# Macaron layer: token-shift feed-forward, causal attention over head pairs, feed-forward

A Trainium2 kernel in raw Bass, and a series of changes to it. Each change is traced through the code, then its result is given.

The kernel normalises 2048 tokens of 128 channels and applies a feed-forward block. It then runs causal attention over eight pairs of heads and ends with a second feed-forward block. Each pair is walked in 40 units: the tensor engine forms scores and weighted values, the scalar engine takes exponentials, the vector and GpSimd engines form the sums, and the sync queue moves operands by DMA. Row maxima are found ahead of use in 80 pieces per pair, and side tasks (projections, row-maximum transposes, sums, output products) are placed at fixed units by the tables SIDE and DVE_SIDE. In the eight banks of ps, scores rotate through 0 to 2, weighted values use 3 and 4, pieces use 5 and 6 (the first pair's early pieces also 0 and 1), and most side tasks use 7. Every engine runs its own instruction stream, and only counting semaphores order one against another.

## The inputs

The reference program's inputs, by name, type and shape:

~~~text
L0_attn_x_q: float32 [1, 2048, 128]
L0_attn_w_q: float32 [16, 64, 128]
L0_attn_w_k: float32 [16, 64, 128]
L0_attn_w_v: float32 [16, 64, 128]
L0_attn_w_o: float32 [1024, 128]
L0_ffn_W_r: float32 [128, 128]
L0_ffn_W_k: float32 [128, 128]
L0_ffn_W_v: float32 [128, 128]
L0_ffn_mu_r: float32 [128]
L0_ffn_mu_k: float32 [128]
~~~

## The kernel

This version passes the check below. Parts that the changes do not touch are left out, as marked.

~~~python
import numpy as np
import concourse.bass as bass
from concourse import mybir
from contextlib import ExitStack
C = 128
T = 2048
H = 16
D = 64
PAIRS = H // 2
CH = 512
NC = T // CH
TB = 128
BPC = CH // TB
NT = T // TB
EPS = 1e-5
SCALE = D ** -0.5
POOL_FROM = 320
UNITS = [(c, j, max(0, j - BPC * c) * TB) for c in range(NC) for j in range(BPC * (c + 1))]
NU = len(UNITS)
LAST = [UNITS.index((c, BPC * (c + 1) - 1, CH - TB)) for c in range(NC)]
PIECES = [(c, b, a, k) for c in range(NC) for b in range(BPC) for a in range(2) for k in range(c + 1)]
NM = len(PIECES)
LEAD = 42
NP = 4
ST_RING = 3
KH, KL, QH, QL = range(4)
PROJ, MROW, SUMS, OUTP, RECIP, NORM = "proj", "mrow", "sums", "outp", "recip", "norm"
SIDE = {1: (SUMS, -1, 3, 0), 4: (MROW, 0, 2, 0), 5: (PROJ, 1, 0, 0), 7: (PROJ, 1, 0, 1),
        8: (PROJ, 1, 0, 2), 9: (OUTP, -1, 3, 0), 10: (SUMS, 0, 0, 0), 11: (PROJ, 1, 1, 0),
        13: (PROJ, 1, 1, 1), 14: (PROJ, 1, 1, 2), 15: (OUTP, 0, 0, 0), 16: (SUMS, 0, 1, 0),
        17: (PROJ, 1, 2, 0), 19: (PROJ, 1, 2, 1), 20: (MROW, 0, 3, 0), 21: (PROJ, 1, 2, 2),
        22: (OUTP, 0, 1, 0), 24: (MROW, 1, 0, 0), 25: (SUMS, 0, 2, 0), 31: (OUTP, 0, 2, 0),
        32: (MROW, 1, 1, 0), 33: (PROJ, 1, 3, 0), 35: (PROJ, 1, 3, 1), 36: (PROJ, 1, 3, 2)}
DVE_SIDE = {3: (RECIP, -1, 3, 0), 7: (NORM, -1, 3, 0), 12: (RECIP, 0, 0, 0), 14: (NORM, 0, 0, 0),
            18: (RECIP, 0, 1, 0), 21: (NORM, 0, 1, 0), 27: (RECIP, 0, 2, 0), 30: (NORM, 0, 2, 0)}
MAXIMA = {3: (2, 0), 19: (3, 0), 23: (0, 1), 31: (1, 1)}
LEAD_0 = 24
SIDE_0 = {u: s for u, s in SIDE.items() if s[1] >= 0 and s[:3] != (MROW, 0, 2)}
SIDE_0.update({0: (PROJ, 0, 3, 0), 1: (PROJ, 0, 3, 1), 2: (PROJ, 0, 3, 2), 9: (MROW, 0, 2, 0)})
MAXIMA_0 = {8: (2, 0), 19: (3, 0), 23: (0, 1), 31: (1, 1)}
def slots_of(p, steps, first=None):
    if p.i is None and p.n == 0:
        return first or {u: s for u, s in steps.items() if s[1] >= 0}
    if p.i is None:
        return {u: s for u, s in steps.items() if s[1] < 1}
    return steps
def pieces_in(p, u):
    def before(u):
        return min(LEAD_0 + 3 * u, LEAD + 2 * u) if p.i is None and p.n == 0 else LEAD + 2 * u
    return [(p, g) if g < NM else (p.ahead(1), g - NM) for g in range(before(u), before(u + 1))
            if g < NM or p.i is not None or p.n == 0]
PE_START = [("mean", 0), ("mean", 1), ("mean", 2), ("mean", 3), ("var", 0), ("var", 1), ("spread", 0),
            ("var", 2), ("spread", 1), ("var", 3), ("spread", 2), ("spread", 3), ("mixed", 0),
            ("mixed", 1), ("value", 0), ("mixed", 2), ("value", 1), ("mean", 4), ("mixed", 3),
            ("value", 2), ("mean", 5), ("var", 4), ("value", 3), ("spread", 4), ("var", 5),
            ("mean", 6), ("spread", 5), ("proj", 0, 0), ("var", 6), ("mean", 7), ("proj", 0, 1),
            ("spread", 6), ("var", 7), ("spread", 7), ("proj", 0, 2), ("proj", 1, 0), ("proj", 1, 1),
            ("proj", 1, 2), ("proj", 2, 0), ("max", 0, 4), ("proj", 2, 1), ("max", 4, 8),
            ("proj", 2, 2), ("max", 8, 12), ("mrow", 0), ("max", 12, 24), ("mrow", 1)]
ACT_START = [("square", 0), ("square", 1), ("square", 2), ("square", 3), ("deviation", 0),
             ("deviation", 1), ("deviation", 2), ("previous", 0), ("deviation", 3), ("previous", 1),
             ("weights",), ("nonlinear", 0), ("previous", 2), ("nonlinear", 1), ("previous", 3),
             ("nonlinear", 2), ("square", 4), ("nonlinear", 3), ("deviation", 4), ("square", 5),
             ("high", 0), ("deviation", 5), ("square", 6), ("proj", 0, 0), ("deviation", 6),
             ("high", 1), ("square", 7), ("proj", 0, 1), ("deviation", 7), ("high", 2),
             ("high", 3), ("proj", 0, 2), ("proj", 1, 0), ("proj", 1, 1), ("proj", 1, 2),
             ("proj", 2, 0), ("proj", 2, 1), ("proj", 2, 2), ("mrow", 0), ("mrow", 1)]
DVE_START = [("center", 0), ("center", 1), ("center", 2), ("center", 3), ("inverse", 0),
             ("inverse", 1), ("scale", 0), ("inverse", 2), ("scale", 1), ("mix", 0), ("inverse", 3),
             ("scale", 2), ("mix", 1), ("scale", 3), ("weights",), ("mix", 2), ("update", 0),
             ("mix", 3), ("update", 1), ("center", 4), ("update", 2), ("center", 5), ("inverse", 4),
             ("update", 3), ("scale", 4), ("inverse", 5), ("center", 6), ("low", 0), ("scale", 5),
             ("inverse", 6), ("proj", 0, 0), ("center", 7), ("low", 1), ("proj", 0, 1), ("scale", 6),
             ("inverse", 7), ("scale", 7), ("low", 2), ("low", 3), ("proj", 1, 0),
             ("proj", 1, 1), ("proj", 2, 0), ("max", 0, 4), ("proj", 2, 1), ("max", 4, 8),
             ("neg", 0), ("max", 8, 24), ("neg", 1)]
HALF = CH // 2
PE_LAST = [("mean", 0), ("mean", 1), ("var", 0), ("var", 1), ("spread", 0), ("spread", 1),
           ("mixed", 0), ("mixed", 1), ("value", 0), ("value", 1)]
ACT_LAST = [("square", 0), ("square", 1), ("deviation", 0), ("deviation", 1), ("previous", 0),
            ("previous", 1), ("nonlinear", 0), ("nonlinear", 1)]
DVE_LAST = [("center", 0), ("center", 1), ("inverse", 0), ("inverse", 1), ("scale", 0), ("scale", 1),
            ("mix", 0), ("mix", 1), ("update", 0), ("update", 1)]
END_FIRST = {0: 19, 1: 25, 2: 32}
PE_END = {0: ("mean",), 1: ("var",), 2: ("spread",), 4: ("mixed",), 5: ("value",)}
ACT_END = {1: ("deviation",), 4: ("gate",)}
DVE_END = {0: ("center", "square"), 1: ("inverse",), 2: ("scale", "previous", "mix"),
           4: ("relu2",), 5: ("update",)}
def end_steps(steps, u):
    return [(name, c) for c, u0 in END_FIRST.items() for name in steps.get(u - u0, ())]
class Pair:
    def __init__(self, n, i=None, eng=None, bases=None):
        self.n, self.i, self.eng, self.bases = n, i, eng, bases
    def ahead(self, k):
        return Pair(self.n + k, self.i, self.eng, self.bases)
    def parity(self):
        return self.n % 2
    def count(self, sem, per_pair, index, each=1):
        fixed = (per_pair * self.n + index + 1) * each
        if self.i is None:
            return fixed
        if sem.name not in self.bases:
            self.bases[sem.name] = self.eng.snap(self.i * (2 * per_pair * each))
        return self.bases[sem.name] + fixed
def wait(eng, sem, pair, per_pair, index, each=1):
    n = pair.count(sem, per_pair, index, each)
    if not (isinstance(n, int) and n <= 0):
        eng.wait_ge(sem, n)
def over_pairs(nc, eng, body):
    body(Pair(0))
    with eng.Fori(0, (PAIRS - 2) // 2) as i:
        bases = {}
        body(Pair(1, i, eng, bases))
        body(Pair(2, i, eng, bases))
    body(Pair(PAIRS - 1))
def macaron_kernel(nc, x_t, w_qkv, w_o, w_r, w_k, w_v, mu_r, mu_k, out_t):
    f32, f32r, bf16 = mybir.dt.float32, mybir.dt.float32r, mybir.dt.bfloat16
    ALU, ACT, AX = mybir.AluOpType, mybir.ActivationFunctionType, mybir.AxisListType
    ctx = ExitStack()
    with ctx:
        def sb(name, shape, dt=f32):
            return ctx.enter_context(nc.sbuf_tensor(name, shape, dt))
        def sem(name):
            return ctx.enter_context(nc.semaphore(name))
# ... lines 125 to 145 left out
        most = sb("most", [128, 2, 8, NC])
        neg = sb("neg", [128, 2, 8])
        mrow = sb("mrow", [8, 128], f32r)
        rinv = sb("rinv", [128, 3 * NT + BPC])
# ... lines 150 to 165 left out
        def piece_of(flat, n):
            return flat[:, n * CH:(n + 1) * CH]
        def span(i):
            if i < 3 * NC - 1:
                return chunk(i % NC), slice(0, CH)
            h = i - (3 * NC - 1)
            return (slice((NC - 1) * CH + h * HALF, (NC - 1) * CH + (h + 1) * HALF),
                    slice(h * HALF, (h + 1) * HALF))
        def norm_of(i):
            return i if i < NC else i + NC
        def xc(i):
            return piece_of(pflat, i % NC) if i < 2 * NC else piece_of(hflat, 0)
        def sq(i):
            return piece_of(pflat, 4 + i % 2) if i < 2 * NC else piece_of(hflat, 1)
        def mixed(i, n):
            if i >= NC:
                return piece_of(hflat, 2 + n)
            return piece_of(pflat, 6 + n) if i % 2 == 0 else (lrow, yraw)[n][:, :]
        def gate_of(i):
            return piece_of(aflat, i % 2) if i < NC else piece_of(lflat, 0)
        def act_of(i):
            return piece_of(aflat, 2 + i % 2) if i < NC else piece_of(lflat, 1)
        def relu_of(i):
            return rb[:, :] if i < NC else piece_of(lflat, 3)
        def gated(i):
            return yn[:, :] if i < NC else piece_of(lflat, 2)
        ps = ctx.enter_context(nc.psum_tensor("ps", [128, 8, CH], f32))
        misc = ps[:, 7, :]
        def bank_of(kind, p, c, k):
            early = kind == PROJ and p.i is None and p.n == 0 and c < NC - 1
            return ps[:, 4, :] if early and (3 * c + k) % 2 else misc
        def max_bank(p, g):
            early = p.i is None and p.n == 0 and g < LEAD_0
            return ((5, 6, 0, 1)[g % 4], 4) if early else (5 + g % 2, 2)
        def norm_bank(i):
            return i % NC if i < 2 * NC else 5 if i < 3 * NC else 0
        def mix_bank(i, n):
            return 4 + n if i < NC else 6 - n if i < 2 * NC else 1 - n
        def value_bank(i):
            return 6 if i < 2 * NC else 1
# ... lines 206 to 225 left out
        def chunk(c):
            return slice(c * CH, (c + 1) * CH)
        def slot_of(u):
            return u % NP
        def st_bank(tile):
            return tile % ST_RING
        @block.sync
        def _(sp):
# ... lines 234 to 242 left out
            def operands(p, c):
                s, par = c % 2, p.parity()
                wait(sp, s_hv, p, 12, 3 * c + 1)
                wait(sp, s_lo, p, 8, 2 * c + 1)
                wait(sp, s_st, p.ahead(-2), 2 * NU, 2 * NU - 1)
                wait(sp, s_st, p.ahead(-1), 2 * NU, 2 * LAST[c] + 1)
                key, query = par * NC + c, 2 * NC + c
                both = slice(key, query + 1, query - key)
                for a in range(2):
                    rows = slice(D * a, D * a + D)
                    for to, k_from, q_from in ((terms1[0:D], KH, QH), (terms1[D:128], KL, QH),
                                               (terms2[0:D], KH, QL)):
                        sp.dma_start(to[:, both, a, :].bitcast(f32),
                                     split[rows, s, k_from:q_from + 1:q_from - k_from, :].bitcast(f32))\
                            .then_inc(d_a[c], 16)
            def row_max(p, c):
                wait(sp, s_mr, p, NC, c)
                sp.dma_start(terms2[64:65, 2 * NC + c, :, :].rearrange("o a t -> o (a t)")
                             .rearrange("o (r t) -> o r t", t=TB).bitcast(f32),
                             mrow[:, :].bitcast(f32)).then_inc(d_m, 16)
            def spread(p, c):
                wait(sp, s_lr, p, NC, c)
                wait(sp, s_rc, p, NC, c - 1)
                for a in range(2):
                    sp.dma_start(rcol[D * a:D * a + D, :], lrow[D * a:D * a + 1, :]
                                 .rearrange("o (r t) -> o r t", t=8)).then_inc(d_l, 16)
                wait(sp, s_rc, p, NC, c)
                wait(sp, d_b, p, NC, c - 1, 32)
                sp.dma_start(irow[:, :].rearrange("o (r t) -> o r t", t=8), icol[:, :]).then_inc(d_i, 16)
                wait(sp, d_i, p, NC, c, 16)
                wait(sp, s_yn, p, NC, c - 1)
                for a in range(2):
                    sp.dma_start(rb[D * a:D * a + D, :], irow[0:1, a * CH:(a + 1) * CH]
                                 .unsqueeze(1).to_broadcast([1, D, CH])).then_inc(d_b, 16)
# ... lines 277 to 280 left out
            sp.dma_start(w_raw[:, :], w_qkv[1]).then_inc(d_w, 16)
            row_max(zero, 0)
            operands(zero, 2)
            row_max(zero, 1)
            operands(zero, 3)
            def body(p):
                more = p.i is not None or p.n < PAIRS - 1
                nxt = p.ahead(1)
                if more:
                    first = 1 + p.n if p.i is None else p.i * 2 + (1 + p.n)
                if more and p.n:
                    wait(sp, s_wl, p, 1, 0)
                    sp.dma_start(w_raw[:, :], w_qkv[bass.ds(first, 1), :, :].rearrange("o c n -> (o c) n"))\
                        .then_inc(d_w, 16)
                if p.n:
                    spread(p.ahead(-1), 3)
                if p.n:
                    row_max(p, 2)
                if more:
                    operands(nxt, 0)
                if not p.n:
                    row_max(p, 2)
                if more:
                    wait(sp, s_op, p.ahead(-1), NC, NC - 1)
                    sp.dma_start(wo[:, nxt.parity(), :],
                                 w_o.rearrange("(n r) c -> n r c", r=128)[bass.ds(first, 1), :, :]
                                 .rearrange("o r c -> (o r) c")).then_inc(d_wo, 16)
                spread(p, 0)
                if more:
                    operands(nxt, 1)
                spread(p, 1)
                row_max(p, 3)
                if more:
                    operands(nxt, 2)
                    row_max(nxt, 0)
                spread(p, 2)
                if more:
                    row_max(nxt, 1)
                    operands(nxt, 3)
            over_pairs(nc, sp, body)
            for i in range(2 * NC, 3 * NC + 1):
                xs, _ = span(i)
                sp.wait_ge(f_x, i - NC + 1)
                sp.dma_start(out_t[:, xs], x[:, xs]).then_inc(d_out, 16)
            sp.wait_ge(d_out, 16 * (NC + 1))
        @block.tensor
        def _(pe):
            def normal(step, i):
                xs, own = span(i)
                blocks = (own.stop - own.start) // TB
                if step == "mean":
                    if i < NC:
                        pe.wait_ge(d_in[i], 16)
                    elif i < 2 * NC:
                        pe.wait_ge(f_x, i - NC + 1)
                    else:
                        pe.wait_ge(s_xa, NC * (PAIRS - 1) + i - 2 * NC + 1)
                        if i == 2 * NC:
                            pe.wait_ge(s_rd, NM * PAIRS)
                        else:
                            pe.wait_ge(f_x, min(i - NC, 2 * NC - 1))
                    pe.matmul(ps[:, norm_bank(i), own], mean_w[:, :], x[:, xs],
                              start=True, stop=True).then_inc(l_mean, 1)
                elif step == "var":
                    pe.wait_ge(l_sq, i + 1)
                    for b in range(own.start // TB, own.start // TB + blocks):
# ... lines 347 to 359 left out
            def feed_forward(step, i):
# ... lines 361 to 368 left out
                else:
                    pe.wait_ge(f_ka, i + 1)
                    if i >= NC:
                        pe.wait_ge(f_r, i + 1)
                    elif i:
                        pe.wait_ge(f_g, i)
                    pe.matmul(ps[:, value_bank(i), own], wf[:, 2, :], act_of(i)[:, own], start=True, stop=True)\
                        .then_inc(f_v, 1)
            tasks = []
            def bank_free(bank):
                before = [t for t in tasks if bank_of(*t).offset == bank.offset]
                if before:
                    tasks.remove(before[0])
                    kind, p, c, k = before[0]
                    if kind == PROJ:
                        if k < 2:
                            wait(pe, s_lo, p, 8, 2 * c + k)
                        else:
                            wait(pe, s_hv, p, 12, 3 * c + 2)
                    else:
                        wait(pe, {MROW: s_mr, SUMS: s_lr, OUTP: s_xa}[kind], p, NC, c)
            def task(kind, p, c, k):
                bank = bank_of(kind, p, c, k)
                bank_free(bank)
                tasks.append((kind, p, c, k))
                if kind == PROJ:
                    if p.i is None and p.n == 0 and k == 0:
                        pe.wait_ge(l_hi, c + 1)
                        pe.wait_ge(l_lo, c + 1)
                    if c == 0 and k == 0:
                        wait(pe, s_wl, p, 1, 0)
                    if k < 2:
                        for n, (w, xx) in enumerate(((wh, xh), (wl, xh), (wh, xl))):
                            mm = pe.matmul(bank[:, :], w[:, k * 128:(k + 1) * 128], xx[:, chunk(c)],
                                           start=n == 0, stop=n == 2)
                    else:
                        for b in range(BPC):
                            t = BPC * c + b
                            for n, (w, xx) in enumerate(((wh, xh), (wl, xh), (wh, xl))):
                                mm = pe.matmul(bank[:, b * TB:(b + 1) * TB], xx[:, t * TB:(t + 1) * TB],
                                               w[:, 256:384], start=n == 0, stop=n == 2)
                    mm.then_inc(s_pj, 1)
                elif kind == MROW:
                    wait(pe, s_nm, p, NC, c)
                    pe.transpose(misc[0:8, 0:128], neg[:, c % 2, :], ident[:, :]).then_inc(s_mt, 1)
                elif kind == SUMS:
                    wait(pe, s_ac, p, NU, LAST[c])
                    wait(pe, s_pa, p, NU, LAST[c])
                    for a in range(2):
                        mm = pe.matmul(misc[D * a:D * a + D, :], ones[:, :], part[:, c % 2, a, :],
                                       start=True, stop=True)
                    mm.then_inc(s_sum, 1)
                else:
                    wait(pe, s_yn, p, NC, c)
                    wait(pe, d_wo, p, 1, 0, 16)
                    pe.matmul(misc[:, :], wo[:, p.parity(), :], yn[:, :], start=True, stop=True)\
                        .then_inc(s_op, 1)
            def piece(p, g):
                c, b, a, k = PIECES[g]
                number, back = max_bank(p, g)
                wait(pe, s_rd, p, NM, g - back)
                if (b, a, k) == (0, 0, 0):
                    wait(pe, d_a[c], p, 1, 0, 96)
                width = CH if k < c else (b + 1) * TB
                bank = ps[:, number, :]
                mm = pe.matmul(bank[:, 0:width], terms1[:, 2 * NC + c, a, b * TB:(b + 1) * TB],
                               terms1[:, p.parity() * NC + k, a, 0:width], start=True, stop=k < c)
                if k == c:
                    mm = pe.matmul(bank[:, width - TB:width], identb[:, :], above[:, :],
                                   start=False, stop=True)
                mm.then_inc(s_mx, 1)
            def scores(p, u, a):
                c, j, off = UNITS[u]
                n = 2 * u + a
                if j == 0 and a == 0:
                    wait(pe, d_m, p, NC, c, 16)
                wait(pe, s_ex, p, 2 * NU, n - ST_RING if n >= ST_RING else n - 2)
                bank = ps[:, st_bank(n), :]
                blk = slice(j % BPC * TB, (j % BPC + 1) * TB)
                pe.matmul(bank[:, off:CH], terms1[:, p.parity() * NC + j // BPC, a, blk],
                          terms1[:, 2 * NC + c, a, off:CH], start=True, stop=False)
                pe.matmul(bank[:, off:CH], terms2[:, p.parity() * NC + j // BPC, a, blk],
                          terms2[:, 2 * NC + c, a, off:CH], start=False, stop=True).then_inc(s_st, 1)
            def weighted(p, u):
                c, j, off = UNITS[u]
                if j == 0:
                    wait(pe, s_yr, p, NC, c - 2)
                    wait(pe, s_hv, p, 12, 3 * c + 2)
                wait(pe, s_ex, p, 2 * NU, 2 * u + 1)
                if j >= BPC * c:
                    wait(pe, s_mk, p, NT, BPC * c + j % BPC)
                for a in range(2):
                    mm = pe.matmul(ps[D * a:D * a + D, 3 + c % 2, off:CH],
                                   vals[:, p.parity() * NT + j, D * a:D * a + D],
                                   prob[:, slot_of(u), a, off:CH],
                                   start=j == 0, stop=u == LAST[c])
                mm.then_inc(s_pv, 1)
            zero = Pair(0)
            pe.wait_ge(s_set, 5)
            for what, *rest in PE_START:
                if what in ("mean", "var", "spread"):
                    normal(what, rest[0])
                elif what in ("mixed", "value"):
                    if rest[0] == 0 and what == "mixed":
                        pe.wait_ge(d_c, 48)
                    feed_forward(what, rest[0])
                elif what == "max":
                    if rest[0] == 0:
                        pe.wait_ge(f_x, NC)
                    for g in range(*rest):
                        piece(zero, g)
                elif what == "proj":
                    task(PROJ, zero, *rest)
                else:
                    task(MROW, zero, rest[0], 0)
            pe.wait_ge(s_set, 6)
            def end_step(step, c):
                if step in ("mixed", "value"):
                    feed_forward(step, NC + c)
                else:
                    normal(step, 2 * NC + c)
            def body(p):
                more = p.i is not None or p.n < PAIRS - 1
                side = slots_of(p, SIDE, SIDE_0)
                for u in range(NU):
                    pieces = pieces_in(p, u)
                    scores(p, u, 0)
                    for ahead, g in pieces[:1]:
                        piece(ahead, g)
                    scores(p, u, 1)
                    if u:
                        weighted(p, u - 1)
                    elif p.n > 0:
                        weighted(p.ahead(-1), NU - 1)
                    for ahead, g in pieces[1:]:
                        piece(ahead, g)
                    if u in side:
                        kind, k, c, n = side[u]
                        task(kind, p.ahead(k), c, n)
                    if not more:
                        for step, c in end_steps(PE_END, u):
                            end_step(step, c)
                if more:
                    tasks.clear()
                    kind, k, c, n = SIDE[max(SIDE)]
                    tasks.append((kind, p.ahead(k), c, n))
            over_pairs(nc, pe, body)
            last = Pair(PAIRS - 1)
            weighted(last, NU - 1)
            task(SUMS, last, NC - 1, 0)
            for h in range(2):
                pe.wait_ge(s_yn, NC * PAIRS + h)
                own = slice(h * HALF, (h + 1) * HALF)
                pe.matmul(ps[:, 2 + h, own], wo[:, last.parity(), :], yn[:, own], start=True, stop=True)\
                    .then_inc(s_op, 1)
            for step, h in PE_LAST:
                end_step(step, NC - 1 + h)
        @block.scalar
        def _(act):
            def step(what, i):
                is_norm = what in ("square", "deviation")
                xs, own = span(i if is_norm else norm_of(i))
                if what == "square":
                    act.wait_ge(l_xc, i + 1)
                    if i >= 2:
                        act.wait_ge(l_var, i - 1 if i < 2 * NC else 3 * NC - 1)
                    act.activation(sq(i)[:, own], xc(i)[:, own], ACT.Square).then_inc(l_sq, 1)
                elif what == "deviation":
                    act.wait_ge(l_var, i + 1)
                    n = (own.stop - own.start) // TB
                    act.activation(rinv[:, BPC * i:BPC * i + n],
                                   ps[:, norm_bank(i), own.start:own.start + n], ACT.Sqrt,
                                   bias=eps[:, 0:1]).then_inc(l_std, 1)
                elif what == "high":
                    act.wait_ge(l_xn, NC + i + 1)
                    act.activation(xh[:, xs], xn[:, 1 + xs.start:1 + xs.stop], ACT.Copy)\
                        .then_inc(l_hi, 1)
                elif what == "previous":
                    act.wait_ge(s_omu, 1)
                    act.wait_ge(l_xn, norm_of(i) + 1)
                    if i >= 2:
                        act.wait_ge(f_z, 2 * (i - 1 if i < NC else 2 * NC - 1))
                    for n in range(2):
                        act.activation(mixed(i, n)[:, own], xn[:, xs], ACT.Copy,
                                       scale=omu[:, n:n + 1]).then_inc(f_t, 1)
                elif what == "gate":
                    act.wait_ge(f_z, 2 * i + 1)
                    if i >= 2:
# ... lines 557 to 570 left out
            def split_weights(p):
                wait(act, d_w, p, 1, 0, 16)
                wait(act, s_pj, p.ahead(-1), 12, 11)
                act.activation(wh[:, :], w_raw[:, :], ACT.Copy).then_inc(s_wh, 1)
            def task(kind, p, c, k):
                bank = bank_of(kind, p, c, k)
                if kind == PROJ:
                    wait(act, s_pj, p, 12, 3 * c + k)
                    if k < 2:
                        if k == 0:
                            if c >= 2:
                                wait(act, d_a[c - 2], p, 1, 0, 96)
                            else:
                                wait(act, d_a[c + 2], p.ahead(-1), 1, 0, 96)
                        act.activation(split[:, c % 2, (QH, KH)[k], :], bank[:, :], ACT.Copy).then_inc(s_hv, 1)
                    else:
                        wait(act, s_pv, p.ahead(-2), NU, NU - 1)
                        v0 = p.parity() * NT + BPC * c
                        act.activation(vals[:, v0:v0 + BPC, :].rearrange("p b c -> p (b c)"), bank[:, :],
                                       ACT.Copy).then_inc(s_hv, 1)
                elif kind == MROW:
                    wait(act, s_mt, p, NC, c)
                    wait(act, d_m, p, NC, c - 1, 16)
                    act.activation(mrow[:, :], misc[0:8, 0:128], ACT.Copy).then_inc(s_mr, 1)
                elif kind == SUMS:
                    wait(act, s_sum, p, NC, c)
                    wait(act, d_l, p, NC, c - 1, 32)
                    act.activation(lrow[:, :], misc[:, :], ACT.Copy).then_inc(s_lr, 1)
                    wait(act, s_pv, p, NU, LAST[c])
                    wait(act, s_yn, p, NC, c - 1)
                    act.activation(yraw[:, :], ps[:, 3 + c % 2, :], ACT.Copy).then_inc(s_yr, 1)
# ... lines 602 to 613 left out
            def body(p):
                more = p.i is not None or p.n < PAIRS - 1
                side = slots_of(p, SIDE, SIDE_0)
                for u in range(NU):
                    c, j, off = UNITS[u]
                    wait(act, s_pv, p, NU, u - NP)
                    wait(act, s_ac, p, NU, u - NP)
                    wait(act, s_pa, p, NU, u - NP)
                    for a in range(2):
                        wait(act, s_st, p, 2 * NU, 2 * u + a)
                        act.activation(prob[:, slot_of(u), a, off:CH], ps[:, st_bank(2 * u + a), off:CH],
                                       ACT.Exp, scale=SCALE).then_inc(s_ex, 1)
# ... lines 626 to 640 left out
        def _(dve):
            def step(what, i):
# ... lines 643 to 672 left out
                elif what == "previous":
                    dve.wait_ge(l_xn, norm_of(i) + 1)
                    for n in range(2):
                        dve.tensor_scalar(mixed(i, n)[:, own], xn[:, xs], omu[:, n:n + 1],
                                          None, ALU.mult).then_inc(f_t, 1)
                elif what == "mix":
                    for n in range(2):
# ... lines 680 to 702 left out
            def split_weights(p):
                wait(dve, s_wh, p, 1, 0)
                wait(dve, s_pj, p.ahead(-1), 12, 11)
                dve.tensor_tensor(wl[:, :], w_raw[:, :], wh[:, :].bitcast(f32), ALU.subtract)\
                    .then_inc(s_wl, 1)
            def task(kind, p, c, k):
                if kind == PROJ and k < 2:
                    wait(dve, s_hv, p, 12, 3 * c + k)
                    if k == 0:
                        if c >= 2:
                            wait(dve, d_a[c - 2], p, 1, 0, 96)
                        else:
                            wait(dve, d_a[c + 2], p.ahead(-1), 1, 0, 96)
                    dve.tensor_tensor(split[:, c % 2, (QL, KL)[k], :], bank_of(kind, p, c, k)[:, :],
                                      split[:, c % 2, (QH, KH)[k], :].bitcast(f32),
                                      ALU.subtract).then_inc(s_lo, 1)
                elif kind == RECIP:
                    wait(dve, d_l, p, NC, c, 32)
                    wait(dve, d_i, p, NC, c - 1, 16)
                    dve.reciprocal(icol[:, :], rcol[:, :]).then_inc(s_rc, 1)
                elif kind == NORM:
                    wait(dve, d_b, p, NC, c, 32)
                    wait(dve, s_yr, p, NC, c)
                    wait(dve, s_op, p, NC, c - 1)
                    dve.tensor_tensor(yn[:, :], yraw[:, :], rb[:, :], ALU.mult).then_inc(s_yn, 1)
                elif kind == OUTP:
                    wait(dve, s_op, p, NC, c)
                    wait(dve, s_xa, p, NC, c - NC)
                    dve.tensor_tensor(x[:, chunk(c)], x[:, chunk(c)], misc[:, :], ALU.add).then_inc(s_xa, 1)
            def piece(p, g):
                c, b, a, k = PIECES[g]
                width = CH if k < c else (b + 1) * TB
                wait(dve, s_mx, p, NM, g)
                dve.tensor_reduce(most[:, c % 2, 4 * a + b, k:k + 1], ps[:, max_bank(p, g)[0], 0:width], AX.X,
                                  ALU.max).then_inc(s_rd, 1)
            def maxima(p, c):
                wait(dve, s_rd, p, NM, max(g for g in range(NM) if PIECES[g][0] == c))
                wait(dve, s_mt, p, NC, c - 2)
                dve.tensor_reduce(neg[:, c % 2, :], most[:, c % 2, :, 0:c + 1], AX.X, ALU.max,
                                  negate=True).then_inc(s_nm, 1)
            def sums(p, u):
                c, j, off = UNITS[u]
                if j == 0 or u == LAST[c]:
                    return
                s, s0 = slot_of(u), slot_of(u - 1)
                wait(dve, s_ex, p, 2 * NU, 2 * u + 1)
                if j >= BPC * c:
                    wait(dve, s_mk, p, NT, BPC * c + j % BPC)
                if j == 1:
                    wait(dve, s_sum, p, NC, c - 2)
                    if off:
                        dve.tensor_copy(part[:, c % 2, :, 0:off], prob[:, s0, :, 0:off])
                    dve.tensor_tensor(part[:, c % 2, :, off:POOL_FROM], prob[:, s0, :, off:POOL_FROM],
                                      prob[:, s, :, off:POOL_FROM], ALU.add).then_inc(s_ac, 2)
                else:
                    wait(dve, s_ac, p, NU, u - 1)
                    dve.tensor_tensor(part[:, c % 2, :, off:POOL_FROM], part[:, c % 2, :, off:POOL_FROM],
                                      prob[:, s, :, off:POOL_FROM], ALU.add)\
                        .then_inc(s_ac, 2 if u == LAST[c] - 1 else 1)
# ... lines 762 to 765 left out
            for what, *rest in DVE_START:
                if what == "weights":
                    split_weights(zero)
                elif what == "max":
                    for g in range(*rest):
                        piece(zero, g)
                elif what == "neg":
                    maxima(zero, rest[0])
                elif what == "proj":
                    task(PROJ, zero, *rest)
                else:
                    step(what, rest[0])
# ... lines 778 to 781 left out
            def end_step(what, c):
                norm = what in ("center", "square", "inverse", "scale")
                step(what, (2 * NC if norm else NC) + c)
            def side(p, u, more):
                for steps in (slots_of(p, SIDE, SIDE_0), slots_of(p, DVE_SIDE)):
                    if u in steps:
                        kind, k, c, n = steps[u]
                        task(kind, p.ahead(k), c, n)
                if u in slots_of(p, MAXIMA, MAXIMA_0):
                    c, k = slots_of(p, MAXIMA, MAXIMA_0)[u]
                    maxima(p.ahead(k), c)
                if u == 4 and more:
                    split_weights(p.ahead(1))
                if not more:
                    for what, c in end_steps(DVE_END, u):
                        end_step(what, c)
            def body(p):
                more = p.i is not None or p.n < PAIRS - 1
                for u in range(NU):
                    pieces = pieces_in(p, u)
                    for ahead, g in pieces[:1]:
                        piece(ahead, g)
                    if u:
                        side(p, u - 1, more)
                        sums(p, u - 1)
                    for ahead, g in pieces[1:]:
                        piece(ahead, g)
                sums(p, NU - 1)
                side(p, NU - 1, more)
            over_pairs(nc, dve, body)
            last = Pair(PAIRS - 1)
            c = NC - 1
            halves = [slice(h * HALF, (h + 1) * HALF) for h in range(2)]
            wait(dve, s_sum, last, NC, c)
            wait(dve, s_pv, last, NU, NU - 1)
            wait(dve, s_op, last, NC, c - 1)
            for h, own in enumerate(halves):
                dve.reciprocal(rb[:, own], misc[:, own]).then_inc(s_rc, 1)
                wait(dve, s_rc, last, NC, c + h)
                dve.tensor_tensor(yn[:, own], ps[:, 3 + c % 2, own], rb[:, own], ALU.mult)\
                    .then_inc(s_yn, 1)
            for h, own in enumerate(halves):
                xs, _ = span(3 * NC - 1 + h)
                wait(dve, s_op, last, NC, c + h)
                dve.tensor_tensor(x[:, xs], x[:, xs], ps[:, 2 + h, own], ALU.add).then_inc(s_xa, 1)
            for what, h in DVE_LAST:
                end_step(what, c + h)
        @block.gpsimd
        def _(pool):
# ... lines 831 to 844 left out
            def body(p):
                for u in range(NU):
                    c, j, off = UNITS[u]
                    s, s0 = slot_of(u), slot_of(u - 1)
                    lo = max(off, POOL_FROM)
                    if j >= BPC * c:
                        wait(pool, s_ex, p, 2 * NU, 2 * u + 1)
                        pool.tensor_tensor(gate[:, u:u + 1], ones[:, 0:1], ones[:, 0:1], ALU.add)
                        diag = prob[:, s, :, off:off + TB]
# ... lines 854 to 856 left out
                    if j == 0:
                        continue
                    wait(pool, s_ex, p, 2 * NU, 2 * u + 1)
                    if j >= BPC * c:
                        wait(pool, s_mk, p, NT, BPC * c + j % BPC)
# ... lines 862 to 865 left out
                    else:
                        wait(pool, s_pa, p, NU, u - 1)
                        pool.tensor_tensor(part[:, c % 2, :, lo:CH], part[:, c % 2, :, lo:CH],
                                           prob[:, s, :, lo:CH], ALU.add).then_inc(s_pa, 1)
            over_pairs(nc, pool, body)
def kernel(**inputs):
# ... lines 872 to 874 left out
    def a(name):
        return np.asarray(inputs["L0_" + name])
    def pairs(w):
        return w.reshape(PAIRS, 2 * D, C).transpose(0, 2, 1)
# ... lines 879 to 887 left out
    args = [nc.dram_tensor(k, v.shape, _mybir.dt.from_np(v.dtype), kind="ExternalInput").ap()
            for k, v in arrays.items()]
    args.append(nc.dram_tensor("out_t", (C, T), _mybir.dt.float32, kind="ExternalOutput").ap())
# ... lines 891 to 895 left out
~~~

## The check

Each version is built for the chip and then run in the instruction-level simulator with its race detector on. The run must end, and the outputs must be finite and agree with the reference within bounds. A version can fail by a data race (a PSUM bank conflict among them), a semaphore race, a deadlock, NaN or inf, wrong values, a read of memory that it has not written, or a refusal by the build. The simulator fills memory that was never written with NaN and refuses most reads of bytes that still belong to an earlier tile.

## Change 1, to the kernel above

~~~diff
--- before.py
+++ after.py
@@ -34,7 +34,7 @@
 DVE_SIDE = {3: (RECIP, -1, 3, 0), 7: (NORM, -1, 3, 0), 12: (RECIP, 0, 0, 0), 14: (NORM, 0, 0, 0),
             18: (RECIP, 0, 1, 0), 21: (NORM, 0, 1, 0), 27: (RECIP, 0, 2, 0), 30: (NORM, 0, 2, 0)}
 MAXIMA = {3: (2, 0), 19: (3, 0), 23: (0, 1), 31: (1, 1)}
-LEAD_0 = 24
+LEAD_0 = 28
 SIDE_0 = {u: s for u, s in SIDE.items() if s[1] >= 0 and s[:3] != (MROW, 0, 2)}
 SIDE_0.update({0: (PROJ, 0, 3, 0), 1: (PROJ, 0, 3, 1), 2: (PROJ, 0, 3, 2), 9: (MROW, 0, 2, 0)})
 MAXIMA_0 = {8: (2, 0), 19: (3, 0), 23: (0, 1), 31: (1, 1)}
@@ -56,7 +56,7 @@
             ("mean", 6), ("spread", 5), ("proj", 0, 0), ("var", 6), ("mean", 7), ("proj", 0, 1),
             ("spread", 6), ("var", 7), ("spread", 7), ("proj", 0, 2), ("proj", 1, 0), ("proj", 1, 1),
             ("proj", 1, 2), ("proj", 2, 0), ("max", 0, 4), ("proj", 2, 1), ("max", 4, 8),
-            ("proj", 2, 2), ("max", 8, 12), ("mrow", 0), ("max", 12, 24), ("mrow", 1)]
+            ("proj", 2, 2), ("max", 8, 12), ("mrow", 0), ("max", 12, 28), ("mrow", 1)]
 ACT_START = [("square", 0), ("square", 1), ("square", 2), ("square", 3), ("deviation", 0),
              ("deviation", 1), ("deviation", 2), ("previous", 0), ("deviation", 3), ("previous", 1),
              ("weights",), ("nonlinear", 0), ("previous", 2), ("nonlinear", 1), ("previous", 3),
@@ -73,7 +73,7 @@
              ("inverse", 6), ("proj", 0, 0), ("center", 7), ("low", 1), ("proj", 0, 1), ("scale", 6),
              ("inverse", 7), ("scale", 7), ("low", 2), ("low", 3), ("proj", 1, 0),
              ("proj", 1, 1), ("proj", 2, 0), ("max", 0, 4), ("proj", 2, 1), ("max", 4, 8),
-             ("neg", 0), ("max", 8, 24), ("neg", 1)]
+             ("neg", 0), ("max", 8, 24), ("neg", 1), ("max", 24, 28)]
 HALF = CH // 2
 PE_LAST = [("mean", 0), ("mean", 1), ("var", 0), ("var", 1), ("spread", 0), ("spread", 1),
            ("mixed", 0), ("mixed", 1), ("value", 0), ("value", 1)]
@@ -440,6 +440,8 @@
             def scores(p, u, a):
                 c, j, off = UNITS[u]
                 n = 2 * u + a
+                if p.i is None and p.n == 0 and n < ST_RING:
+                    wait(pe, s_rd, p, NM, LEAD_0 - 1)
                 if j == 0 and a == 0:
                     wait(pe, d_m, p, NC, c, 16)
                 wait(pe, s_ex, p, 2 * NU, n - ST_RING if n >= ST_RING else n - 2)
~~~

The change raises LEAD_0 to 28, extends the "max" entries of both start lists, and makes the first pair's first three scores wait on s_rd. Two things are to be checked: whether the new s_rd wait covers every early piece in the banks that those scores overwrite, and whether the tensor engine can reach pieces 24 to 27 with d_a[2] and s_rd satisfied.

With LEAD_0 at 28, `max_bank` puts pieces 24 to 27 in banks 5, 6, 0 and 1, and `st_bank` sends scores 0, 1 and 2 to banks 0, 1 and 2. `wait(pe, s_rd, p, NM, LEAD_0 - 1)` is a wait for 27 + 1 = 28. The vector engine reads pieces in index order and adds one each, so 28 means that pieces 26 and 27 are read too. Later pieces use banks 5 and 6 only; piece 28 waits for s_rd >= 27, which covers piece 24 in bank 5.

Piece 24 waits for d_a[2] >= 96, six DMAs of 16 in `operands(zero, 2)`. Ahead of it, `row_max(zero, 0)` needs s_mr >= 1, which follows ("mrow", 0), and PE_START has that before ("max", 12, 28). s_hv >= 8 and s_lo >= 6 come from projections issued earlier still.

Pieces 24 to 27 wait for s_rd of 21 to 24, supplied by ("max", 8, 24). ("neg", 1) waits only for s_rd >= 24, so ("max", 24, 28) then brings s_rd to 28 without any score.

Verdict: it passes the check.

Result: the version passed the check.

## Change 2, to the kernel above

~~~diff
--- before.py
+++ after.py
@@ -44,6 +44,8 @@
     if p.i is None:
         return {u: s for u, s in steps.items() if s[1] < 1}
     return steps
+def split_slot(p):
+    return 4 if p.i is None and p.n == 0 else 2
 def pieces_in(p, u):
     def before(u):
         return min(LEAD_0 + 3 * u, LEAD + 2 * u) if p.i is None and p.n == 0 else LEAD + 2 * u
@@ -312,9 +314,9 @@
                 row_max(p, 3)
                 if more:
                     operands(nxt, 2)
-                    row_max(nxt, 0)
                 spread(p, 2)
                 if more:
+                    row_max(nxt, 0)
                     row_max(nxt, 1)
                     operands(nxt, 3)
             over_pairs(nc, sp, body)
@@ -496,12 +498,14 @@
                     for ahead, g in pieces[:1]:
                         piece(ahead, g)
                     scores(p, u, 1)
-                    if u:
-                        weighted(p, u - 1)
-                    elif p.n > 0:
-                        weighted(p.ahead(-1), NU - 1)
                     for ahead, g in pieces[1:]:
                         piece(ahead, g)
+                    if u % 2 == 0:
+                        for back in (2, 1):
+                            if u:
+                                weighted(p, u - back)
+                            elif p.n > 0:
+                                weighted(p.ahead(-1), NU - back)
                     if u in side:
                         kind, k, c, n = side[u]
                         task(kind, p.ahead(k), c, n)
@@ -514,6 +518,7 @@
                     tasks.append((kind, p.ahead(k), c, n))
             over_pairs(nc, pe, body)
             last = Pair(PAIRS - 1)
+            weighted(last, NU - 2)
             weighted(last, NU - 1)
             task(SUMS, last, NC - 1, 0)
             for h in range(2):
~~~

The change issues weighted in twos at even units, after the pieces, with two calls left after the loop; it also moves row_max(nxt, 0) behind spread(p, 2) and adds a function split_slot. Two things are to be checked: whether s_pv still advances in time for the scalar engine to reuse prob slots, and whether the reordered sync queue lets d_m and the spread semaphores advance without a cycle.

At each even unit u the tensor engine issues `weighted` for u - 2 and u - 1. Unit 0 takes 38 and 39 of the previous pair, and the two calls after the loop take those of the last, so s_pv gains 40 per pair and ends at 320. The scalar engine's unit u waits for `weighted` of u - 4. That is issued in tensor unit u - 2 for even u and u - 3 for odd u, and needs exponentials of units up to u - 3. The pieces now ahead of it wait for vector reads, which stand behind side tasks and sums of no later than two units back. LAST values 3, 11 and 23 are served in units 4, 12 and 24, before the SUMS slots 10, 16 and 25; 39 is served in unit 0, before slot 1.

On the sync queue `spread(p, 2)` needs s_lr from slot 25, s_rc from RECIP at 27 and s_yn from NORM at 21. The delayed `row_max(nxt, 0)` raises d_m, first awaited by the scalar engine's MROW at slot 32. SUMS at 25 needs, besides s_ac and s_pa of unit 23, s_mr of slot 24, whose d_m comes from `row_max(p, 3)`, earlier in the queue. No circle closes, and `split_slot` is never called.

Verdict: it passes the check.

Result: the version passed the check.

## Change 3, on top of change 1

~~~diff
--- before.py
+++ after.py
@@ -440,8 +440,6 @@
             def scores(p, u, a):
                 c, j, off = UNITS[u]
                 n = 2 * u + a
-                if p.i is None and p.n == 0 and n < ST_RING:
-                    wait(pe, s_rd, p, NM, LEAD_0 - 1)
                 if j == 0 and a == 0:
                     wait(pe, d_m, p, NC, c, 16)
                 wait(pe, s_ex, p, 2 * NU, n - ST_RING if n >= ST_RING else n - 2)
@@ -516,6 +514,7 @@
                     tasks.append((kind, p.ahead(k), c, n))
             over_pairs(nc, pe, body)
             last = Pair(PAIRS - 1)
+            weighted(last, NU - 2)
             weighted(last, NU - 1)
             task(SUMS, last, NC - 1, 0)
             for h in range(2):
@@ -805,9 +804,12 @@
                         piece(ahead, g)
                     if u:
                         side(p, u - 1, more)
-                        sums(p, u - 1)
                     for ahead, g in pieces[1:]:
                         piece(ahead, g)
+                    if u and u % 2 == 0:
+                        sums(p, u - 2)
+                        sums(p, u - 1)
+                sums(p, NU - 2)
                 sums(p, NU - 1)
                 side(p, NU - 1, more)
             over_pairs(nc, dve, body)
~~~

The change removes the s_rd wait from scores, adds weighted(last, NU - 2) after the tensor engine's loop, and makes the vector engine issue sums in twos. Two things are to be checked: whether the first scores write ps banks 0 and 1 only after the early pieces there are read, and whether each unit of the last pair is accumulated by weighted exactly once.

LEAD_0 is 28, so `max_bank` has piece 26 in bank 0 and piece 27 in bank 1. In PE_START, piece 27 waits for s_rd >= 24. ("mrow", 1) waits for s_nm >= 2, raised after s_rd >= 24, while DVE_START puts ("max", 24, 28) behind ("neg", 1). The tensor engine therefore enters unit 0 knowing of reads 0 to 23. `scores(p, u, 0)` then writes bank 0: its s_ex index -2 is dropped, and d_m >= 16 stems from ("neg", 0). The `tensor_reduce` of piece 26, released by s_mx >= 27, reads bank 0 with nothing between the two. Piece 28 waits only for s_rd >= 27, so `scores(p, u, 1)` leaves piece 27 in bank 1 equally open.

In the last pair, `weighted(p, u - 1)` at u = 39 already adds unit 38. The added `weighted(last, NU - 2)` adds it again with start false, doubling its product in columns 256 to 511 of bank 4. That second fault lies after the last loop, whereas bank 0 is overwritten in the first pair's unit 0, where a score can replace piece 26 before its maximum is taken.

Verdict: it fails with a data race.

Result: the version failed with a data race.

~~~text
PsumBankConflict: PSUM bank conflict (core 0): DVE READ(ps) and the earlier PE WRITE(ps) both use PSUM bank 0, partitions 0-31, and nothing orders them: the earlier instruction is PE instruction #187 and engine DVE is only synchronized with PE instructions through #183. Two engines may not access one 2048-byte PSUM bank within the same 32-partition quadrant at the same time, reads included and whether or not their bytes overlap (here partitions 0-127 on PE and 0-127 on DVE): the bank is one single-ported RAM per partition and the hardware does not arbitrate. On trn2 the NEFF runs to completion and NRT reports TRAINIUM_NC_ERROR_TYPE_PSUM_COLLISION (NRT_EXEC_COMPLETED_WITH_ERR, code 1004), a colliding read can return corrupted data and a colliding Activation or DVE write is mostly dropped; measured for every pairing of a PE write, an Activation read or write and a DVE read or write in one block, clean across quadrants and across banks. Order the two with a semaphore wait, or put them on different banks. (neuron-cc's scheduler fences such pairs, in a pass concourse does not run; Tile serializes the accesses to each PSUM bank.)
[cut]
~~~

## Change 4, on top of change 2

~~~diff
--- before.py
+++ after.py
@@ -25,14 +25,14 @@
 ST_RING = 3
 KH, KL, QH, QL = range(4)
 PROJ, MROW, SUMS, OUTP, RECIP, NORM = "proj", "mrow", "sums", "outp", "recip", "norm"
-SIDE = {1: (SUMS, -1, 3, 0), 4: (MROW, 0, 2, 0), 5: (PROJ, 1, 0, 0), 7: (PROJ, 1, 0, 1),
+SIDE = {1: (SUMS, -1, 3, 0), 4: (MROW, 0, 2, 0), 6: (PROJ, 1, 0, 0), 7: (PROJ, 1, 0, 1),
         8: (PROJ, 1, 0, 2), 9: (OUTP, -1, 3, 0), 10: (SUMS, 0, 0, 0), 11: (PROJ, 1, 1, 0),
-        13: (PROJ, 1, 1, 1), 14: (PROJ, 1, 1, 2), 15: (OUTP, 0, 0, 0), 16: (SUMS, 0, 1, 0),
-        17: (PROJ, 1, 2, 0), 19: (PROJ, 1, 2, 1), 20: (MROW, 0, 3, 0), 21: (PROJ, 1, 2, 2),
-        22: (OUTP, 0, 1, 0), 24: (MROW, 1, 0, 0), 25: (SUMS, 0, 2, 0), 31: (OUTP, 0, 2, 0),
-        32: (MROW, 1, 1, 0), 33: (PROJ, 1, 3, 0), 35: (PROJ, 1, 3, 1), 36: (PROJ, 1, 3, 2)}
+        13: (PROJ, 1, 1, 1), 14: (PROJ, 1, 1, 2), 16: (OUTP, 0, 0, 0), 17: (SUMS, 0, 1, 0),
+        18: (PROJ, 1, 2, 0), 19: (PROJ, 1, 2, 1), 20: (MROW, 0, 3, 0), 21: (PROJ, 1, 2, 2),
+        23: (OUTP, 0, 1, 0), 24: (MROW, 1, 0, 0), 25: (SUMS, 0, 2, 0), 32: (OUTP, 0, 2, 0),
+        33: (MROW, 1, 1, 0), 34: (PROJ, 1, 3, 0), 35: (PROJ, 1, 3, 1), 37: (PROJ, 1, 3, 2)}
 DVE_SIDE = {3: (RECIP, -1, 3, 0), 7: (NORM, -1, 3, 0), 12: (RECIP, 0, 0, 0), 14: (NORM, 0, 0, 0),
-            18: (RECIP, 0, 1, 0), 21: (NORM, 0, 1, 0), 27: (RECIP, 0, 2, 0), 30: (NORM, 0, 2, 0)}
+            19: (RECIP, 0, 1, 0), 21: (NORM, 0, 1, 0), 27: (RECIP, 0, 2, 0), 30: (NORM, 0, 2, 0)}
 MAXIMA = {3: (2, 0), 19: (3, 0), 23: (0, 1), 31: (1, 1)}
 LEAD_0 = 24
 SIDE_0 = {u: s for u, s in SIDE.items() if s[1] >= 0 and s[:3] != (MROW, 0, 2)}
@@ -44,8 +44,6 @@
     if p.i is None:
         return {u: s for u, s in steps.items() if s[1] < 1}
     return steps
-def split_slot(p):
-    return 4 if p.i is None and p.n == 0 else 2
 def pieces_in(p, u):
     def before(u):
         return min(LEAD_0 + 3 * u, LEAD + 2 * u) if p.i is None and p.n == 0 else LEAD + 2 * u
@@ -83,7 +81,7 @@
             ("previous", 1), ("nonlinear", 0), ("nonlinear", 1)]
 DVE_LAST = [("center", 0), ("center", 1), ("inverse", 0), ("inverse", 1), ("scale", 0), ("scale", 1),
             ("mix", 0), ("mix", 1), ("update", 0), ("update", 1)]
-END_FIRST = {0: 19, 1: 25, 2: 32}
+END_FIRST = {0: 19, 1: 25, 2: 33}
 PE_END = {0: ("mean",), 1: ("var",), 2: ("spread",), 4: ("mixed",), 5: ("value",)}
 ACT_END = {1: ("deviation",), 4: ("gate",)}
 DVE_END = {0: ("center", "square"), 1: ("inverse",), 2: ("scale", "previous", "mix"),
@@ -314,9 +312,9 @@
                 row_max(p, 3)
                 if more:
                     operands(nxt, 2)
+                    row_max(nxt, 0)
                 spread(p, 2)
                 if more:
-                    row_max(nxt, 0)
                     row_max(nxt, 1)
                     operands(nxt, 3)
             over_pairs(nc, sp, body)
~~~

The change shifts several SIDE slots, one DVE_SIDE slot and END_FIRST[2] later, removes split_slot, and puts row_max(nxt, 0) back before spread(p, 2). Two things are to be checked: whether the shifted slots keep an order in which every engine's waits, the sync queue's included, can be met, and whether the end steps starting at unit 33 all fit before NU and follow their OUTP.

SIDE keeps its task sequence with distinct slots, so `bank_free` meets the same predecessors. The tensor engine runs slot u in unit u, the vector engine in unit u + 1 after that unit's first piece. For c = 1, SUMS at 17 feeds `spread(p, 1)`, then RECIP at 19, NORM at 21 and OUTP at 23; vector unit 24 raises s_xa, freeing misc for MROW at 24. For c = 2 the slots are 25, 27, 30 and 32, then MROW at 33. RECIP at 19 now stands directly ahead of the maxima that MROW at 20 awaits, but its d_l comes from slot 17. PROJ at 34 raises s_lo in vector unit 35, in time for slot 35. On the sync queue `row_max(nxt, 0)` follows slot 24 and `spread(p, 2)` slot 25, and d_m precedes MROW at 33.

END_FIRST[2] = 33 with offsets up to 5 ends at 38, below NU = 40. Its mean waits for s_xa >= 31, which OUTP at 32 raises in vector unit 33, and for f_x >= 6, from the update at 25 + 5 = 30. Chunks 0 and 1 start at 19 and 25, after OUTP at 16 and 23.

Verdict: it passes the check.

Result: the version passed the check.

## Change 5, to the kernel above

~~~diff
--- before.py
+++ after.py
@@ -34,7 +34,7 @@
 DVE_SIDE = {3: (RECIP, -1, 3, 0), 7: (NORM, -1, 3, 0), 12: (RECIP, 0, 0, 0), 14: (NORM, 0, 0, 0),
             18: (RECIP, 0, 1, 0), 21: (NORM, 0, 1, 0), 27: (RECIP, 0, 2, 0), 30: (NORM, 0, 2, 0)}
 MAXIMA = {3: (2, 0), 19: (3, 0), 23: (0, 1), 31: (1, 1)}
-LEAD_0 = 24
+LEAD_0 = 34
 SIDE_0 = {u: s for u, s in SIDE.items() if s[1] >= 0 and s[:3] != (MROW, 0, 2)}
 SIDE_0.update({0: (PROJ, 0, 3, 0), 1: (PROJ, 0, 3, 1), 2: (PROJ, 0, 3, 2), 9: (MROW, 0, 2, 0)})
 MAXIMA_0 = {8: (2, 0), 19: (3, 0), 23: (0, 1), 31: (1, 1)}
@@ -56,7 +56,7 @@
             ("mean", 6), ("spread", 5), ("proj", 0, 0), ("var", 6), ("mean", 7), ("proj", 0, 1),
             ("spread", 6), ("var", 7), ("spread", 7), ("proj", 0, 2), ("proj", 1, 0), ("proj", 1, 1),
             ("proj", 1, 2), ("proj", 2, 0), ("max", 0, 4), ("proj", 2, 1), ("max", 4, 8),
-            ("proj", 2, 2), ("max", 8, 12), ("mrow", 0), ("max", 12, 24), ("mrow", 1)]
+            ("proj", 2, 2), ("max", 8, 12), ("mrow", 0), ("max", 12, 24)]
 ACT_START = [("square", 0), ("square", 1), ("square", 2), ("square", 3), ("deviation", 0),
              ("deviation", 1), ("deviation", 2), ("previous", 0), ("deviation", 3), ("previous", 1),
              ("weights",), ("nonlinear", 0), ("previous", 2), ("nonlinear", 1), ("previous", 3),
@@ -73,7 +73,7 @@
              ("inverse", 6), ("proj", 0, 0), ("center", 7), ("low", 1), ("proj", 0, 1), ("scale", 6),
              ("inverse", 7), ("scale", 7), ("low", 2), ("low", 3), ("proj", 1, 0),
              ("proj", 1, 1), ("proj", 2, 0), ("max", 0, 4), ("proj", 2, 1), ("max", 4, 8),
-             ("neg", 0), ("max", 8, 24), ("neg", 1)]
+             ("neg", 0), ("max", 8, 24), ("neg", 1), ("max", 24, 34)]
 HALF = CH // 2
 PE_LAST = [("mean", 0), ("mean", 1), ("var", 0), ("var", 1), ("spread", 0), ("spread", 1),
            ("mixed", 0), ("mixed", 1), ("value", 0), ("value", 1)]
~~~

The change raises LEAD_0 to 34, removes ("mrow", 1) from PE_START, leaves that list's last "max" entry ending at 24, and appends ("max", 24, 34) to DVE_START. Two things are to be checked: whether the tensor engine issues every piece whose s_mx count the vector engine awaits, and whether each s_mt count awaited by the scalar engine's MROW tasks is produced.

PE_START's last "max" entry ends at 24, and in unit 0 `pieces_in` begins at min(34, 42) = 34, so the tensor engine never issues the first pair's pieces 24 to 33. Piece 34 waits for s_rd >= 33 while the vector engine, at s_rd = 24, awaits s_mx >= 25: a stall. ACT_START still names ("mrow", 1), which needs s_mt >= 2; PE_START raises one, and the next MROW in SIDE_0 is at unit 9, beyond piece 34.

One access is held back by neither stall. Unit 0 opens with `scores(p, u, 0)`, ahead of piece 34, and writes bank 0. Piece 22 lies there, since `(5, 6, 0, 1)[g % 4]` at 22 is 0. Piece 23, the last one issued, waits for s_rd >= 20, covering reads 0 to 19. The score's s_ex index -2 is dropped, and d_m >= 16 goes back to ("neg", 0), which covers eight reads. With ("mrow", 1) gone from PE_START, no wait for s_nm >= 2 precedes it. The `tensor_reduce` of piece 22, released by s_mx >= 23, is therefore unordered against the score's write, and can read scores or collide in the bank.

Verdict: it fails with a data race.

Result: the version failed with a data race.

~~~text
PsumBankConflict: PSUM bank conflict (core 0): DVE READ(ps) and the earlier PE WRITE(ps) both use PSUM bank 0, partitions 0-31, and nothing orders them: the earlier instruction is PE instruction #181 and engine DVE is only synchronized with PE instructions through #177. Two engines may not access one 2048-byte PSUM bank within the same 32-partition quadrant at the same time, reads included and whether or not their bytes overlap (here partitions 0-127 on PE and 0-127 on DVE): the bank is one single-ported RAM per partition and the hardware does not arbitrate. On trn2 the NEFF runs to completion and NRT reports TRAINIUM_NC_ERROR_TYPE_PSUM_COLLISION (NRT_EXEC_COMPLETED_WITH_ERR, code 1004), a colliding read can return corrupted data and a colliding Activation or DVE write is mostly dropped; measured for every pairing of a PE write, an Activation read or write and a DVE read or write in one block, clean across quadrants and across banks. Order the two with a semaphore wait, or put them on different banks. (neuron-cc's scheduler fences such pairs, in a pass concourse does not run; Tile serializes the accesses to each PSUM bank.)
[cut]
~~~
